# A change to a kernel

A Trainium2 kernel in raw Bass. Each change is traced through the code before it is run; then its result is given, and at the end why.

## The inputs

From the reference program:

~~~python
kernel_name = 'mk_adaln_d1_jaxref_r8_c5f8dd'
~~~

The reference program's inputs, by name, type and shape:

~~~text
L0_attn_x: float32 [8, 256, 128]
L0_attn_Wq: float32 [128, 64]
L0_attn_Wk: float32 [128, 64]
L0_attn_Wv: float32 [128, 64]
L0_attn_Wo: float32 [64, 128]
L0_attn_bo: float32 [128]
L0_attn_Wg: float32 [128, 1]
L0_attn_bg: float32 [1]
L0_attn_decay_param: float32 [1]
L0_ffn_gate_w: float32 [8, 128]
L0_ffn_shared_gate: float32 [256, 128]
L0_ffn_shared_up: float32 [256, 128]
L0_ffn_shared_down: float32 [128, 256]
L0_ffn_r_gate: float32 [8, 256, 128]
L0_ffn_r_up: float32 [8, 256, 128]
L0_ffn_r_down: float32 [8, 128, 256]
L0_c: float32 [8, 128]
L0_wmod: float32 [128, 768]
~~~

## The kernel

This version passes the check below. Parts that the changes do not touch are left out, as marked.

~~~python
from contextlib import ExitStack
import concourse.bass as bass
from concourse import mybir
F32 = mybir.dt.float32
BF16 = mybir.dt.bfloat16
I32 = mybir.dt.int32
ACT = mybir.ActivationFunctionType
ALU = mybir.AluOpType
AX_X = mybir.AxisListType.X
P = 128
B, L, D = 8, 256, 128
M = 64
F, E = 256, 8
FB = F // P
TPB = L // P
NT = B * TPB
NV = NT + E - 1
ROW = 2 * D + 1
G, TG = 4, NT // 4
BG = B // G
RING = 4
OG = -(-(NV + 4) // RING)
CHUNKS = [(0, 1), (1, 2), (2, 4), (4, 8), (8, 12), (12, 16)]
GATE_BANK, UP_BANK = (0, 2, 5), (1, 3, 4)
CHUNK_BANK = (4, 5, 6, 4, 5, 6)
EPS = 1e-5
DECAY_MIN, DECAY_MAX = 0.9, 0.999
ds = bass.ds
def adaln_block(nc, x, proj, row, c, modin, w_gu, w_down, out):
    sorted_rows = nc.dram_tensor("sorted_rows", (NT * P, ROW), F32).ap()
    gate_rows = nc.dram_tensor("gate_rows", (2, B, D), F32).ap()
    with ExitStack() as ctx:
        def sb(name, shape, dt=F32):
            return ctx.enter_context(nc.sbuf_tensor(name, shape, dt))
        def sem(name):
            return ctx.enter_context(nc.semaphore(name))
        bank = [ctx.enter_context(nc.psum_tensor(f"bank{i}", [P, 512], F32)) for i in range(8)]
        x_all = sb("x_all", [P, NT, D])
        projs = sb("projs", [M, 4 * D])
        rowb = sb("rowb", [P, D + 2])
        c_in = sb("c_in", [P, B])
        mods = sb("mods", [P, 6 * D + 1 + E])
        wgu = sb("wgu", [P, (E + 1) * 2 * F])
        wdn = sb("wdn", [P, (E + 1) * FB * D])
        c_t = c_in[:]
        wmod = mods[:, 0:6 * D]
        wg_col = mods[:, 6 * D:1 + 6 * D]
        gate_w = mods[:, 1 + 6 * D:1 + 6 * D + E]
        onef = sb("onef", [P, 2 * P])
        ident = sb("ident", [P, 2 * P])
        upto_self = sb("upto_self", [P, P], BF16)
        oneb = sb("oneb", [P, P], BF16)
        rev_i = sb("rev_i", [P, E], I32)
        rev = sb("rev", [P, E])
        tile_end_i = sb("tile_end_i", [P, NT - 1], I32)
        tile_end = sb("tile_end", [P, NT - 1])
        before_i = sb("before_i", [P, NV], I32)
        before = sb("before", [P, NV])
        tiles_i = sb("tiles_i", [P, NT - 1], I32)
        tiles_f = sb("tiles_f", [P, NT - 1])
        row_i = sb("row_i", [P, E - 1], I32)
        row_f = sb("row_f", [P, E - 1])
        first0 = sb("first0", [P, E * NT])
        mhalf = sb("mhalf", [P, NT])
        eps = sb("eps", [P, TPB])
        sigs = sb("sigs", [P, 9])
        warm = sb("warm", [P, 1])
        siluc = sb("siluc", [P, 8])
        decay = sb("decay", [P, 1])
        decay_pow = sb("decay_pow", [P, 3 * P])
        shsc = sb("shsc", [P, 4, B])
        gneg = sb("gneg", [B, D])
        gabs = sb("gabs", [B, D])
        gsign = sb("gsign", [B, D])
        grow = sb("grow", [B, 2 * D])
        ga_all = sb("ga_all", [P, B, D])
        gb_all = sb("gb_all", [P, B, D])
        ga_first = sb("ga_first", [P, 2, D])
        gabo = sb("gabo", [P, B, D])
        a_sb = sb("a_sb", [P, D])
        wvo = sb("wvo", [P, D])
        wvog = sb("wvog", [P, B * (D + 2)])
        st1 = sb("st1", [P, NT, 6])
        mv1 = sb("mv1", [P, NT, 2])
        ve1 = sb("ve1", [P, NT])
        rstd1 = sb("rstd1", [P, NT])
        xn1 = [sb(f"xn1_{s}", [P, L]) for s in range(2)]
        h_t = [sb(f"h_t{s}", [P, L]) for s in range(2)]
        q_t = [sb(f"q_t{s}", [P, L]) for s in range(2)]
        gate = [sb(f"gate{s}", [P, TPB]) for s in range(2)]
        gate2 = [sb(f"gate2_{s}", [P, TPB]) for s in range(2)]
        vo = [sb(f"vo{s}", [P, L]) for s in range(2)]
        p_t = [sb(f"p_t{s}", [P, 3 * P]) for s in range(2)]
        st2 = [sb(f"st2_{s}", [P, TPB, 6]) for s in range(2)]
        mv2 = [sb(f"mv2_{s}", [P, TPB, 2]) for s in range(2)]
        ve2 = [sb(f"ve2_{s}", [P, TPB]) for s in range(2)]
        rstd2 = [sb(f"rstd2_{s}", [P, TPB]) for s in range(2)]
        xn2 = [sb(f"xn2_{s}", [P, L]) for s in range(2)]
        score = [sb(f"score{s}", [P, TPB]) for s in range(2)]
        xb = sb("xb", [P, B * L])
        x1 = sb("x1", [P, NT, D])
        h2_all = sb("h2_all", [P, B * L])
        pay = sb("pay", [P, NT, ROW])
        top = sb("top", [P, NT])
        eq = sb("eq", [P, NT, E])
        cand = sb("cand", [P, NT, E])
        best = sb("best", [P, NT])
        one_hot = sb("one_hot", [P, E, NT], BF16)
        upto = sb("upto", [P, E, NT])
        ends = sb("ends", [P, E])
        base = sb("base", [P, E])
        place = sb("place", [P, E, NT])
        pos = sb("pos", [P, NT], I32)
        ended = sb("ended", [P, NT - 1, E - 1])
        boundary = sb("boundary", [P, NT - 1])
        passed = sb("passed", [P, NV, NT - 1])
        tile = sb("tile", [P, NV])
        tile_start = sb("tile_start", [P, OG * RING])
        expert = sb("expert", [P, OG * RING])
        ends_row = sb("ends_row", [P, E - 1])
        behind = sb("behind", [P, NV, E - 1])
        owner = sb("owner", [P, NV])
        mask = sb("mask", [P, NV])
        offsets = sb("offsets", [P, OG, 2, RING], I32)
        weights_at = sb("weights_at", [P, NV + 1], I32)
        sum_at = sb("sum_at", [P, NV + 1], I32)
        sg = [sb(f"sg{f}", [P, 512]) for f in range(FB)]
        acts = [sb(f"acts{s}", [P, FB * 512]) for s in range(2)]
        shg = [sb(f"shg{s}", [P, 512]) for s in range(2)]
# ... lines 130 to 136 left out
        c_landed, row_in, proj_in = sem("c_landed"), sem("row_in"), sem("proj_in")
        mod_gate_in, mod_in = sem("mod_gate_in"), sem("mod_in")
        x_in = [sem(f"x_in{i}") for i in range(4)]
        shared_in, routed_in = sem("shared_in"), sem("routed_in")
        scattered = sem("scattered")
        base_out = sem("base_out")
        rows_in = [sem(f"rows_in{n}") for n in range(len(CHUNKS))]
        added = sem("added")
        const_step, const_ready = sem("const_step"), sem("const_ready")
        sig_ready, setup_step = sem("sig_ready"), sem("setup_step")
        silu_ready, mod_done, mod_ready = sem("silu_ready"), sem("mod_done"), sem("mod_ready")
        merge_done, merge_ready = sem("merge_done"), sem("merge_ready")
        grow_ready, ga_done, ga_ready = sem("grow_ready"), sem("ga_done"), sem("ga_ready")
        grow_out = [sem("ga_out"), sem("gb_out")]
        gab_in = [sem("ga_in"), sem("gb_all_in")]
        wg_ready, wvog_ready, gabo_ready = sem("wg_ready"), sem("wvog_ready"), sem("gabo_ready")
        decay_ready = sem("decay_ready")
        stat1_ready, ve1_ready, rstd1_ready = sem("stat1_ready"), sem("ve1_ready"), sem("rstd1_ready")
        xn1_ready, t1_done, h_ready = sem("xn1_ready"), sem("t1_done"), sem("h_ready")
        q_done, q_ready, vo_done, vo_ready = sem("q_done"), sem("q_ready"), sem("vo_done"), sem("vo_ready")
        gate_step, gate2_step = sem("gate_step"), sem("gate2_step")
        s_done, p_ready, y_done = sem("s_done"), sem("p_ready"), sem("y_done")
        xb_ready, x1_ready, st2_step = sem("xb_ready"), sem("x1_ready"), sem("st2_step")
        mv2_ready, ve2_step, rstd2_ready = sem("mv2_ready"), sem("ve2_step"), sem("rstd2_ready")
        xn2_ready, t2_done, h2_ready = sem("xn2_ready"), sem("t2_done"), sem("h2_ready")
        logit_done, top_ready, score_ready = sem("logit_done"), sem("top_ready"), sem("score_ready")
        t3_done, xs_ready, gb_in = sem("t3_done"), sem("xs_ready"), sem("gb_in")
        route_step, hot_ready, rank_done = sem("route_step"), sem("hot_ready"), sem("rank_done")
        pos_ready, visits_ready = sem("pos_ready"), sem("visits_ready")
        shgu_done, shsilu_ready, shact_ready = sem("shgu_done"), sem("shsilu_ready"), sem("shact_ready")
        shdown_done, shg_ready, base_ready = sem("shdown_done"), sem("shg_ready"), sem("base_ready")
        xr_done, xr_ready = sem("xr_done"), sem("xr_ready")
        w_ready, gu_done, silu_e_ready = sem("w_ready"), sem("gu_done"), sem("silu_e_ready")
        act_ready, down_done, sum_ready = sem("act_ready"), sem("down_done"), sem("sum_ready")
        y_ready = sem("y_ready")
        block = ctx.enter_context(nc.Block())
        x_tiles = x.rearrange("b (t p) d -> p (b t) d", p=P)
        out_tiles = out.rearrange("b (t p) d -> p (b t) d", p=P)
        out_rows = out.rearrange("b l d -> (b l) d")
        sorted_tiles = sorted_rows.rearrange("(j p) c -> p j c", p=P)
        SH = E * 2 * F
        SHD = E * FB * D
        @block.sync
        def _(sp):
            sp.dma_start(c_in[:], c).then_inc(c_landed, 16)
            sp.dma_start(mods[:, 0:2 * D], modin[:, 0:2 * D]).then_inc(mod_gate_in, 16)
            sp.dma_start(x_all[:, 0:4, :], x_tiles[:, 0:4, :]).then_inc(x_in[0], 16)
            sp.dma_start(mods[:, 2 * D:], modin[:, 2 * D:]).then_inc(mod_in, 16)
            for i in range(1, 4):
                sp.dma_start(x_all[:, 4 * i:4 * i + 4, :], x_tiles[:, 4 * i:4 * i + 4, :]).then_inc(x_in[i], 16)
            sp.dma_start(wgu[:, SH:], w_gu[:, SH:]).then_inc(shared_in, 16)
            sp.dma_start(wdn[:, SHD:], w_down[:, SHD:]).then_inc(shared_in, 16)
# ... lines 189 to 198 left out
            for t in range(TPB):
                sp.dma_start(pay[:, t:NT:TPB, D:2 * D], gb_all[:]).then_inc(gb_in, 16)
            def base(g):
                sp.wait_ge(base_ready, g + 1)
                sp.dma_start(out_tiles[:, g * TG:(g + 1) * TG, :], x1[:, g * TG:(g + 1) * TG, :]).then_inc(base_out, 16)
# ... lines 204 to 213 left out
        def _(pool):
            nc.gpsimd.memset(onef[:], 1.0).then_inc(const_step, 1)
            pool.wait_ge(const_step, 1)
            nc.gpsimd.affine_select(out=ident[:], in_=onef[:], compare_op=ALU.is_equal, fill=0.0, base=0,
                                    pattern=[[-1, 2 * P]], channel_multiplier=1)
            nc.gpsimd.memset(mhalf[:], -0.5)
            nc.gpsimd.memset(eps[:], EPS).then_inc(const_ready, 1)
            nc.gpsimd.memset(oneb[:], 1.0).then_inc(const_step, 1)
            nc.gpsimd.memset(upto_self[:], -1.0).then_inc(const_step, 1)
# ... lines 223 to 229 left out
            nc.gpsimd.iota(row_i[:], pattern=[[0, E - 1]], base=0, channel_multiplier=1)
            nc.gpsimd.iota(pay[:, :, 2 * D:ROW].bitcast(I32), pattern=[[P, NT]], base=0,
                           channel_multiplier=1)
            nc.gpsimd.memset(first0[:], 1.0).then_inc(const_step, 1)
# ... lines 234 to 242 left out
            nc.gpsimd.memset(sum_at[:], 0)
            nc.gpsimd.memset(expert[:], 0.0).then_inc(const_ready, 1)
            def rstd_first(part, lo, hi):
                pool.wait_ge(stat1_ready, part + 1)
                nc.gpsimd.tensor_scalar(ve1[:, lo:hi], mv1[:, lo:hi, 1], EPS, None, ALU.add).then_inc(ve1_ready, 1)
                pool.wait_ge(ve1_ready, part + 1)
                nc.gpsimd.tensor_tensor(rstd1[:, lo:hi], ve1[:, lo:hi], mhalf[:, lo:hi], ALU.pow).then_inc(rstd1_ready, 1)
            wv = wvog[:].rearrange("p (b n) -> p b n", b=B)
            def weights(b):
                if b < 2:
                    pool.wait_ge(ga_ready, 1)
                    ga = ga_first[:, b, :]
                else:
                    pool.wait_ge(gab_in[0], 16)
                    ga = ga_all[:, b, :]
                nc.gpsimd.tensor_tensor(wv[:, b, 0:D], ga, wvo[:], ALU.mult).then_inc(wvog_ready, 1)
            def residual(b):
                ga = ga_first[:, b, :] if b < 2 else ga_all[:, b, :]
                nc.gpsimd.tensor_tensor(gabo[:, b, :], ga, rowb[:, 0:D], ALU.mult).then_inc(gabo_ready, 1)
                pool.wait_ge(gabo_ready, b + 1)
                nc.gpsimd.tensor_tensor(
                    xb[:, b * L:(b + 1) * L].rearrange("p (t d) -> p t d", t=TPB), x_all[:, b * TPB:(b + 1) * TPB, :],
                    gabo[:, b:b + 1, :].to_broadcast([P, TPB, D]), ALU.add).then_inc(xb_ready, 1)
            def rstd(b):
                s = b % 2
                pool.wait_ge(mv2_ready, b + 1)
                nc.gpsimd.tensor_tensor(ve2[s][:], mv2[s][:, :, 1], eps[:, 0:TPB], ALU.add).then_inc(ve2_step, 1)
                pool.wait_ge(ve2_step, b + 1)
                nc.gpsimd.tensor_tensor(rstd2[s][:], ve2[s][:], mhalf[:, 0:TPB], ALU.pow).then_inc(rstd2_ready, 1)
            rstd_first(0, 0, 4)
            pool.wait_ge(mod_in, 16)
            nc.gpsimd.tensor_copy(wv[:, :, D], wg_col.to_broadcast([P, B])).then_inc(wg_ready, 1)
            pool.wait_ge(merge_ready, 1)
            weights(0)
            weights(1)
            pool.wait_ge(row_in, 16)
            for i in range(4):
                pool.wait_ge(x_in[i], 16)
            residual(0)
            rstd_first(1, 4, 8)
            weights(2)
            residual(1)
            rstd_first(2, 8, NT)
            rstd(0)
            for b in range(1, B):
                if b + 2 < B:
                    weights(b + 2)
                if b + 1 < B:
                    residual(b + 1)
                rstd(b)
            nc.gpsimd.memset(routed[:], 0.0).then_inc(const_ready, 1)
            pool.wait_ge(pos_ready, 1)
            pool.wait_ge(gb_in, 16 * TPB)
            for t in range(NT):
                if t == 0:
                    pool.wait_ge(xs_ready, B - 1)
                if t == NT - TPB:
                    pool.wait_ge(xs_ready, B)
                nc.gpsimd.indirect_dma_start(sorted_rows, bass.IndirectOffsetOnAxis(pos[:, t:t + 1], 0),
                                             pay[:, t, :], None).then_inc(scattered, 16)
            pool.wait_ge(base_out, 16 * G)
            for t in range(NT):
# ... lines 305 to 308 left out
        def _(act):
# ... lines 310 to 320 left out
            def h_out(b):
                act.wait_ge(t1_done, b + 1)
                if b >= 2:
                    act.wait_ge(s_done, b - 1)
                    act.wait_ge(vo_done, b - 1)
                nc.scalar.activation(h_t[b % 2][:], bank[0][:, 0:L], ACT.Identity, bias=shsc[:, 0, b:b + 1],
                                     scale=shsc[:, 1, b:b + 1]).then_inc(h_ready, 1)
            def h2_out(b):
                if b == 0:
                    act.wait_ge(mod_ready, 2)
                act.wait_ge(t2_done, b + 1)
                nc.scalar.activation(h2_all[:, b * L:(b + 1) * L], bank[5][:, 0:L], ACT.Identity,
                                     bias=shsc[:, 2, b:b + 1], scale=shsc[:, 3, b:b + 1]).then_inc(h2_ready, 1)
            def gate_out(b):
                act.wait_ge(vo_done, b + 1)
                nc.scalar.activation(gate[b % 2][:], bank[2][:].rearrange("p (t n) -> p t n", t=TPB)[:, :, D],
                                     ACT.Sigmoid, bias=rowb[:, D:D + 1]).then_inc(gate_step, 1)
            def q_out(b):
                act.wait_ge(q_done, b + 1)
                nc.scalar.copy(q_t[b % 2][:], bank[1][:, 0:L]).then_inc(q_ready, 1)
            def gate2_out(b):
                act.wait_ge(gate_step, b + 1)
                nc.scalar.activation(gate2[b % 2][:], gate[b % 2][:], ACT.Square).then_inc(gate2_step, 1)
            def score_out(b):
                act.wait_ge(top_ready, b + 1)
                nc.scalar.activation(score[b % 2][:], top[:, b * TPB:(b + 1) * TPB], ACT.Sigmoid).then_inc(score_ready, 1)
            def vo_out(b):
                s = b % 2
                act.wait_ge(gate2_step, b + 1)
                if b >= 2:
                    act.wait_ge(y_done, b - 1)
                for t in range(TPB):
                    last = nc.scalar.mul(vo[s][:, t * D:(t + 1) * D], bank[2][:, t * 256:t * 256 + D],
                                         gate2[s][:, t:t + 1])
                last.then_inc(vo_ready, 1)
            def xs_out(b):
                act.wait_ge(score_ready, b + 1)
                act.wait_ge(t3_done, b + 1)
                for t in range(TPB):
                    last = nc.scalar.mul(pay[:, b * TPB + t, 0:D], bank[7][:, t * D:(t + 1) * D],
                                         score[b % 2][:, t:t + 1])
                last.then_inc(xs_ready, 1)
            act.wait_ge(mod_ready, 1)
            for b in range(B + 3):
                if b == 0:
                    act.wait_ge(ga_done, 1)
                    nc.scalar.copy(ga_first[:].rearrange("p b d -> p (b d)"), bank[4][:, 0:2 * D]).then_inc(ga_ready, 1)
                if b < B:
                    h_out(b)
                if 4 <= b <= B:
                    xs_out(b - 4)
                if b >= 3:
                    h2_out(b - 3)
                if b > B:
                    xs_out(b - 4)
                if b < B:
                    gate_out(b)
                    q_out(b)
                    gate2_out(b)
                if b >= 3:
                    score_out(b - 3)
                if b < B:
                    vo_out(b)
            xs_out(B - 1)
            def shared_silu(h):
                act.wait_ge(shgu_done, h + 1)
                if h >= FB:
                    act.wait_ge(shact_ready, h - 1)
                nc.scalar.activation(sg[h % FB][:], bank[GATE_BANK[h % 3]][:], ACT.Silu).then_inc(shsilu_ready, 1)
            for h in range(G * FB):
                shared_silu(h)
            def rows_t_out(n):
                lo, hi = CHUNKS[n]
                act.wait_ge(xr_done, n + 1)
                nc.scalar.copy(xs_all[:, lo * P:hi * P], bank[CHUNK_BANK[n]][:, 0:(hi - lo) * P]).then_inc(xr_ready, 1)
            def load_weights_at(g):
                _, values = nc.values_load_multi_w_load_instructions(
                    weights_at[0:1, ds(g * RING, RING)], engines=(mybir.EngineType.Activation,),
                    min_val=0, max_val=(E - 1) * 2 * F, skip_runtime_bounds_check_because="an expert's weights' start")
                return values
            def weights_out(v, s, start):
                if not isinstance(v, int) or v >= RING:
                    act.wait_ge(gu_done, v - RING + 1)
                nc.scalar.copy(w_now[s][:], wgu[:, ds(start, 2 * F)]).then_inc(w_ready, 1)
            def silu_out(v, s):
                act.wait_ge(gu_done, v + 1)
                if not isinstance(v, int) or v >= 2:
                    act.wait_ge(act_ready, v - 1)
                nc.scalar.activation(sge[s][:], bank[s][:, 0:F], ACT.Silu).then_inc(silu_e_ready, 1)
# ... lines 410 to 428 left out
                    v = i * RING + (2 + k)
                    weights_out(v + 2, k, starts[k])
                    silu_out(v, k % 2)
            for v in range(2 + (NV - 4) // RING * RING, NV):
                if (v + 2) % RING == 0 and v + 2 < NV:
                    starts = load_weights_at((v + 2) // RING)
                if v + 2 < NV:
                    weights_out(v + 2, (v + 2) % RING, starts[(v + 2) % RING])
                silu_out(v, v % 2)
        @block.vector
        def _(dve):
            steps = [0]
            def chain(ins, signal=setup_step):
                steps[0] += 1
                ins.then_inc(signal, 1)
                dve.wait_ge(signal, steps[0])
            def stats1(lo, hi):
                for t in range(lo, hi):
                    if t % 4 == 0:
                        dve.wait_ge(x_in[t // 4], 16)
                    last = nc.vector.bn_stats(st1[:, t, :], x_all[:, t, :])
                chain(last)
                for t in range(lo, hi):
                    last = nc.vector.bn_aggr(mv1[:, t, :], st1[:, t, :])
                last.then_inc(stat1_ready, 1)
            logits = bank[6][:, 0:NT * E].rearrange("p (t e) -> p t e", t=NT)
            def choose(lo, hi):
                n = hi - lo
                if lo == 0:
                    dve.wait_ge(const_ready, 2)
                dve.wait_ge(top_ready, hi // TPB)
                chain(nc.vector.tensor_tensor(eq[:, lo:hi, :], logits[:, lo:hi, :],
                                              top[:, lo:hi].unsqueeze(2).to_broadcast([P, n, E]), ALU.is_equal))
                chain(nc.vector.tensor_tensor(cand[:, lo:hi, :], eq[:, lo:hi, :], rev[:].unsqueeze(1).to_broadcast([P, n, E]), ALU.mult))
                chain(nc.vector.tensor_reduce(best[:, lo:hi], cand[:, lo:hi, :], AX_X, ALU.max))
                nc.vector.tensor_tensor(one_hot[:, :, lo:hi].rearrange("p e t -> p t e"), cand[:, lo:hi, :],
                                        best[:, lo:hi].unsqueeze(2).to_broadcast([P, n, E]),
                                        ALU.is_equal).then_inc(hot_ready, 1)
            dve.wait_ge(sig_ready, 1)
            nc.vector.tensor_tensor(siluc[:], sigs[:, 0:8], c_t, ALU.mult).then_inc(silu_ready, 1)
            stats1(0, 4)
            def gate_rows_out(h):
                dve.wait_ge(mod_done, 1)
                graw = bank[6][0:B, h * D:(h + 1) * D]
                nc.vector.tensor_scalar(gsign[:], graw, 0.0, 0.5, ALU.is_ge, ALU.subtract)
                chain(nc.vector.tensor_scalar(gneg[:], graw, -2.0, None, ALU.mult))
                chain(nc.vector.scalar_tensor_tensor(out=gabs[:], in0=graw, scalar=2.0, in1=gneg[:], op0=ALU.mult,
                                                     op1=ALU.max))
                ins = nc.vector.scalar_tensor_tensor(out=grow[:, h * D:(h + 1) * D], in0=gabs[:], scalar=0.5,
                                                     in1=gsign[:], op0=ALU.max, op1=ALU.mult)
                ins.then_inc(grow_ready, 1)
                return ins
            def norm1(b):
                s = b % 2
                dve.wait_ge(rstd1_ready, min(b // 2 + 1, 3))
                if b >= 2:
                    dve.wait_ge(t1_done, b - 1)
                for t in range(TPB):
                    g = b * TPB + t
                    last = nc.vector.tensor_scalar(xn1[s][:, t * D:(t + 1) * D], x_all[:, g, :], mv1[:, g, 0:1],
                                                   rstd1[:, g:g + 1], ALU.subtract, ALU.mult)
                last.then_inc(xn1_ready, 1)
            def norm2(b):
                s = b % 2
                dve.wait_ge(rstd2_ready, b + 1)
                if b >= 2:
                    dve.wait_ge(t2_done, b - 1)
                for t in range(TPB):
                    last = nc.vector.tensor_scalar(xn2[s][:, t * D:(t + 1) * D], x1[:, b * TPB + t, :],
                                                   mv2[s][:, t, 0:1], rstd2[s][:, t:t + 1], ALU.subtract, ALU.mult)
                last.then_inc(xn2_ready, 1)
            def masked(b):
                dve.wait_ge(s_done, b + 1)
                if b >= 2:
                    dve.wait_ge(y_done, b - 1)
                nc.vector.tensor_tensor(p_t[b % 2][:], bank[3][:, 0:3 * P], decay_pow[:], ALU.mult).then_inc(p_ready, 1)
            def top_logit(b):
                dve.wait_ge(logit_done, b + 1)
                nc.vector.tensor_reduce(top[:, b * TPB:(b + 1) * TPB], bank[6][:, b * TPB * E:(b + 1) * TPB * E].rearrange(
                    "p (t e) -> p t e", t=TPB), AX_X, ALU.max).then_inc(top_ready, 1)
            def attended(b):
                s = b % 2
                dve.wait_ge(y_done, b + 1)
                dve.wait_ge(xb_ready, b + 1)
                nc.vector.tensor_tensor(x1[:, b * TPB:(b + 1) * TPB, :], bank[4][:, 0:L].rearrange("p (t d) -> p t d", t=TPB),
                                        xb[:, b * L:(b + 1) * L].rearrange("p (t d) -> p t d", t=TPB), ALU.add
                                        ).then_inc(x1_ready, 1)
            def stats2(b):
                s = b % 2
                dve.wait_ge(x1_ready, b + 1)
                for t in range(TPB):
                    last = nc.vector.bn_stats(st2[s][:, t, :], x1[:, b * TPB + t, :])
                last.then_inc(st2_step, 1)
            def moments2(b):
                s = b % 2
                dve.wait_ge(st2_step, b + 1)
                for t in range(TPB):
                    last = nc.vector.bn_aggr(mv2[s][:, t, :], st2[s][:, t, :])
                last.then_inc(mv2_ready, 1)
            def modulation_out(h):
                dve.wait_ge(mod_done, 2 + h)
                mod_t = bank[(1, 7)[h]][:, 2 * h * B:(2 * h + 2) * B].rearrange("p (k b) -> p k b", k=2)
                nc.vector.tensor_copy(shsc[:, 2 * h, :], mod_t[:, 0, :])
                nc.vector.tensor_scalar(shsc[:, 2 * h + 1, :], mod_t[:, 1, :], 1.0, None, ALU.add).then_inc(mod_ready, 1)
            gate_rows_out(0)
# ... lines 534 to 540 left out
            chain(nc.vector.tensor_scalar(decay[:], sigs[:, 8:9], DECAY_MAX - DECAY_MIN, DECAY_MIN, ALU.mult, ALU.add))
            dve.wait_ge(const_ready, 1)
            chain(nc.vector.tensor_tensor_scan(decay_pow[:, 0:2 * P], decay[:].to_broadcast([P, 2 * P]), ident[:], 0.0,
                                               ALU.mult, ALU.add))
            chain(nc.vector.tensor_copy(decay_pow[:, 2 * P:3 * P], decay_pow[:, 0:P]))
# ... lines 546 to 573 left out
            with nc.allow_low_precision(reason="whole numbers below 2^24"):
                nc.vector.tensor_reduce(pos[:], place[:].rearrange("p e t -> p t e"), AX_X, ALU.add).then_inc(pos_ready, 1)
            def visits():
                chain(nc.vector.tensor_tensor(ended[:], ends[:, 0:E - 1].unsqueeze(1).to_broadcast([P, NT - 1, E - 1]),
                                              tile_end[:].unsqueeze(2).to_broadcast([P, NT - 1, E - 1]), ALU.is_le))
                chain(nc.vector.tensor_reduce(boundary[:], ended[:], AX_X, ALU.add))
                chain(nc.vector.tensor_tensor(boundary[:], boundary[:], tiles_f[:], ALU.add))
                chain(nc.vector.tensor_tensor(passed[:], boundary[:].unsqueeze(1).to_broadcast([P, NV, NT - 1]),
                                              before[:].unsqueeze(2).to_broadcast([P, NV, NT - 1]), ALU.is_le))
                chain(nc.vector.tensor_reduce(tile[:], passed[:], AX_X, ALU.add))
                nc.vector.scalar_tensor_tensor(out=expert[:, 4:NV + 4], in0=before[:], scalar=1.0, in1=tile[:],
                                               op0=ALU.add, op1=ALU.subtract)
# ... lines 586 to 592 left out
                chain(nc.vector.tensor_tensor(behind[:], ends_row[:].unsqueeze(1).to_broadcast([P, NV, E - 1]),
                                              tile_start[:, 2:NV + 2].unsqueeze(2).to_broadcast([P, NV, E - 1]), ALU.is_le))
                chain(nc.vector.tensor_reduce(owner[:], behind[:], AX_X, ALU.add))
                nc.vector.tensor_tensor(mask[:], owner[:], expert[:, 4:NV + 4], ALU.is_equal).then_inc(visits_ready, 1)
            def shared_act(h):
                g = h // FB
                dve.wait_ge(shsilu_ready, h + 1)
                if g >= 2:
                    dve.wait_ge(shdown_done, g - 1)
                nc.vector.tensor_tensor(acts[g % 2][:, (h % FB) * 512:(h % FB + 1) * 512], bank[UP_BANK[h % 3]][:],
                                        sg[h % FB][:], ALU.mult).then_inc(shact_ready, 1)
            def shared_out(g):
                s = g % 2
                dve.wait_ge(shdown_done, g + 1)
                gb = gb_all[:, g * BG:(g + 1) * BG, :]
                nc.vector.tensor_tensor(
                    shg[s][:].rearrange("p (b t d) -> p b t d", b=BG, t=TPB),
                    bank[6 + s][:].rearrange("p (b t d) -> p b t d", b=BG, t=TPB),
                    gb.unsqueeze(2).to_broadcast([P, BG, TPB, D]), ALU.mult).then_inc(shg_ready, 1)
                dve.wait_ge(shg_ready, g + 1)
                nc.vector.tensor_tensor(x1[:, g * TG:(g + 1) * TG, :], x1[:, g * TG:(g + 1) * TG, :],
                                        shg[s][:].rearrange("p (t d) -> p t d", t=TG), ALU.add).then_inc(base_ready, 1)
# ... lines 615 to 624 left out
            def act_out(v, s):
                dve.wait_ge(silu_e_ready, v + 1)
                if not isinstance(v, int) or v >= 2:
                    dve.wait_ge(down_done, v - 1)
                nc.vector.tensor_tensor(acte[s][:], bank[s][:, F:2 * F], sge[s][:], ALU.mult).then_inc(act_ready, 1)
            def load_places(g):
                _, values = nc.values_load_multi_w_load_instructions(
                    sum_at[0:1, ds(g * RING, RING)], engines=(mybir.EngineType.DVE,),
                    min_val=0, max_val=(NT - 1) * D, skip_runtime_bounds_check_because="a tile's start")
                return values
            def sum_out(v, s, place):
                dve.wait_ge(down_done, v + 1)
                if not isinstance(v, int) or v >= 1:
                    dve.wait_ge(sum_ready, v)
                nc.vector.scalar_tensor_tensor(out=routed[:, ds(place, D)], in0=bank[2 + s][:, 0:D],
                                               scalar=mask[:, ds(v, 1)], in1=routed[:, ds(place, D)],
                                               op0=ALU.mult, op1=ALU.add).then_inc(sum_ready, 1)
            def y_out(t):
                if isinstance(t, int) and t == 0:
                    for n in range(len(CHUNKS)):
                        dve.wait_ge(rows_in[n], 16)
                dve.wait_ge(sum_ready, t + E)
                nc.vector.tensor_tensor(y[:, ds(t, 1), :].rearrange("p a d -> p (a d)"), routed[:, ds(t * D, D)],
                                        rows[:, ds(t, 1), D:2 * D].rearrange("p a d -> p (a d)"),
                                        ALU.mult).then_inc(y_ready, 1)
            FIRST = E + 2
            act_out(0, 0)
            act_out(1, 1)
            dve.wait_ge(visits_ready, 1)
            dve.wait_ge(const_ready, 3)
            for v in range(2, 2 + 2 * RING):
                if (v - 2) % RING == 0:
                    sums = load_places((v - 2) // RING)
                act_out(v, v % 2)
                sum_out(v - 2, v % 2, sums[(v - 2) % RING])
            with dve.Fori(2, (NV - 2) // RING) as i:
                for k in range(RING):
                    v = i * RING + (2 + k)
                    act_out(v, k % 2)
                    if k == 0:
                        sums = load_places(i)
                    y_out(i * RING + (2 + k - FIRST))
                    sum_out(v - 2, k % 2, sums[k])
            for v in range(2 + (NV - 2) // RING * RING, NV + 2):
                if v < NV:
                    act_out(v, v % 2)
                    y_out(v - FIRST)
                if (v - 2) % RING == 0:
                    sums = load_places((v - 2) // RING)
                sum_out(v - 2, v % 2, sums[(v - 2) % RING])
                y_out(v - FIRST + 1)
        @block.tensor
        def _(pe):
            pe.wait_ge(mod_gate_in, 16)
            pe.wait_ge(silu_ready, 1)
            nc.tensor.matmul(bank[6][0:B, 0:2 * D], siluc[:], wmod[:, 0:2 * D], start=True, stop=True).then_inc(mod_done, 1)
            pe.wait_ge(proj_in, 16)
            nc.tensor.matmul(bank[3][:, 0:D], projs[:, 0:D], projs[:, D:2 * D], start=True, stop=True)
            nc.tensor.matmul(bank[3][:, D:2 * D], projs[:, 2 * D:3 * D], projs[:, 3 * D:4 * D], start=True,
                             stop=True).then_inc(merge_done, 1)
            pe.wait_ge(mod_in, 16)
            def modulation(n):
                for m in (n, n + 1):
                    last = nc.tensor.matmul(bank[(1, 7)[n // 2]][:, m * B:(m + 1) * B], wmod[:, (2 + m) * D:(3 + m) * D],
                                            siluc[:], start=True, stop=True)
                last.then_inc(mod_done, 1)
            modulation(0)
            def t1(b):
                pe.wait_ge(xn1_ready, b + 1)
                if b >= 1:
                    pe.wait_ge(h_ready, b)
                for t in range(TPB):
                    last = nc.tensor.transpose(bank[0][:, t * P:(t + 1) * P], xn1[b % 2][:, t * D:(t + 1) * D], ident[:, 0:P])
                last.then_inc(t1_done, 1)
            def project(b):
                s = b % 2
                pe.wait_ge(h_ready, b + 1)
                pe.wait_ge(wvog_ready, b + 1)
                if b >= 1:
                    pe.wait_ge(vo_ready, b)
                    pe.wait_ge(q_ready, b)
                for t in range(TPB):
                    last = nc.tensor.matmul(bank[2][:, t * 256:t * 256 + D + 1], h_t[s][:, t * P:(t + 1) * P],
                                            wvog[:, b * (D + 2):b * (D + 2) + D + 1], start=True, stop=True)
                last.then_inc(vo_done, 1)
                nc.tensor.matmul(bank[1][:, 0:L], a_sb[:], h_t[s][:], start=True, stop=True).then_inc(q_done, 1)
            def scores(b):
                s = b % 2
                pe.wait_ge(q_ready, b + 1)
                if b >= 1:
                    pe.wait_ge(p_ready, b)
                nc.tensor.matmul(bank[3][:, 0:L], h_t[s][:, 0:P], q_t[s][:], start=True, stop=True)
                nc.tensor.matmul(bank[3][:, L:L + P], h_t[s][:, P:L], q_t[s][:, P:L], start=True, stop=True).then_inc(s_done, 1)
            def attend(b):
                s = b % 2
                pe.wait_ge(p_ready, b + 1)
                pe.wait_ge(vo_ready, b + 1)
                if b >= 1:
                    pe.wait_ge(x1_ready, b)
                else:
                    pe.wait_ge(ga_ready, 1)
                nc.tensor.matmul(bank[4][:, 0:D], p_t[s][:, 0:P], vo[s][:, 0:D], start=True, stop=True)
                nc.tensor.matmul(bank[4][:, D:2 * D], p_t[s][:, P:2 * P], vo[s][:, 0:D], start=True, stop=False)
                nc.tensor.matmul(bank[4][:, D:2 * D], p_t[s][:, 2 * P:3 * P], vo[s][:, D:2 * D], start=False,
                                 stop=True).then_inc(y_done, 1)
            def t2(b):
                pe.wait_ge(xn2_ready, b + 1)
                if b >= 1:
                    pe.wait_ge(h2_ready, b)
                for t in range(TPB):
                    last = nc.tensor.transpose(bank[5][:, t * P:(t + 1) * P], xn2[b % 2][:, t * D:(t + 1) * D], ident[:, 0:P])
                last.then_inc(t2_done, 1)
            def router(b):
                pe.wait_ge(h2_ready, b + 1)
                if b >= 1:
                    pe.wait_ge(top_ready, b)
                if b == B - 1:
                    pe.wait_ge(hot_ready, 1)
                for g in range(b * TPB, (b + 1) * TPB):
                    last = nc.tensor.matmul(bank[6][:, g * E:(g + 1) * E], h2_all[:, g * P:(g + 1) * P], gate_w,
                                            start=True, stop=True)
                last.then_inc(logit_done, 1)
                if b >= 1:
                    pe.wait_ge(xs_ready, b)
                for t in range(TPB):
                    g = b * TPB + t
                    last = nc.tensor.transpose(bank[7][:, t * D:(t + 1) * D], h2_all[:, g * P:(g + 1) * P], ident[:, 0:P])
                last.then_inc(t3_done, 1)
            pe.wait_ge(const_ready, 1)
            def shared_up(h, u):
                g, f = h // FB, h % FB
                return nc.tensor.matmul(bank[(GATE_BANK, UP_BANK)[u][h % 3]][:],
                                        wgu[:, SH + u * F + f * P:SH + u * F + (f + 1) * P],
                                        h2_all[:, g * 512:(g + 1) * 512], start=True, stop=True)
            pe.wait_ge(grow_ready, 1)
            for b in range(2):
                last = nc.tensor.matmul(bank[4][:, b * D:(b + 1) * D], ident[0:B, b:b + 1].to_broadcast([B, P]),
                                        grow[:, 0:D], start=True, stop=True)
            last.then_inc(ga_done, 1)
            t1(0)
            modulation(2)
            pe.wait_ge(merge_ready, 1)
            pe.wait_ge(wg_ready, 1)
            for b in range(B + 3):
                if b < B and b > 0:
                    t1(b)
                if 0 <= b - 1 < B:
                    scores(b - 1)
                if b >= 3:
                    t2(b - 3)
                if b < B:
                    project(b)
                if b == B:
                    pe.wait_ge(shared_in, 32)
                    shared_up(0, 0)
                if b == B + 1:
                    shared_up(0, 1).then_inc(shgu_done, 1)
                if b == B + 2:
                    shared_up(1, 0)
                if b >= 3:
                    router(b - 3)
                if 0 <= b - 1 < B:
                    attend(b - 1)
            shared_up(1, 1).then_inc(shgu_done, 1)
            pe.wait_ge(hot_ready, 2)
            hot = one_hot[:].rearrange("p e t -> p (e t)")
            nc.tensor.matmul(bank[6][:, 0:NT * E], upto_self[:], hot, start=True, stop=True)
            nc.tensor.matmul(bank[6][:, NT * E:2 * NT * E], oneb[:], hot, start=True, stop=True).then_inc(rank_done, 1)
            def shared_half(h):
                if h >= 3:
                    pe.wait_ge(shact_ready, h - 2)
                shared_up(h, 0)
                shared_up(h, 1).then_inc(shgu_done, 1)
            def shared_down(g):
                pe.wait_ge(shact_ready, g * FB + FB)
                if g == 0:
                    pe.wait_ge(pos_ready, 1)
                if g == 1:
                    pe.wait_ge(xs_ready, B)
                if g >= 2:
                    pe.wait_ge(base_ready, g - 1)
                for t in range(TG):
                    for f in range(FB):
                        last = nc.tensor.matmul(bank[6 + g % 2][:, t * D:(t + 1) * D],
                                                acts[g % 2][:, f * 512 + t * P:f * 512 + (t + 1) * P],
                                                wdn[:, SHD + f * D:SHD + (f + 1) * D], start=(f == 0), stop=(f == FB - 1))
                last.then_inc(shdown_done, 1)
            for g in range(G):
                if g + 1 < G:
                    shared_half(2 * g + 2)
                shared_down(g)
# ... lines 816 to 819 left out
            def t_rows(n):
                lo, hi = CHUNKS[n]
                pe.wait_ge(rows_in[n], 16)
                if n == 2:
                    pe.wait_ge(base_ready, G)
                if n >= 3:
                    pe.wait_ge(xr_ready, n - 2)
                for t in range(lo, hi):
                    last = nc.tensor.transpose(bank[CHUNK_BANK[n]][:, (t - lo) * P:(t - lo + 1) * P], rows[:, t, 0:D],
                                               ident[:, 0:P])
                last.then_inc(xr_done, 1)
            def gate_up(v, s, k, chunks, start):
                pe.wait_ge(w_ready, v + 1)
                pe.wait_ge(xr_ready, chunks)
                if not isinstance(v, int) or v >= 2:
                    pe.wait_ge(act_ready, v - 1)
                for n in range(2 * FB):
                    last = nc.tensor.matmul(bank[s][:, n * P:(n + 1) * P], w_now[k][:, n * P:(n + 1) * P],
                                            xs_all[:, ds(start, P)], start=True, stop=True)
                last.then_inc(gu_done, 1)
            def down(v, s, start):
                pe.wait_ge(act_ready, v + 1)
                if not isinstance(v, int) or v >= 2:
                    pe.wait_ge(sum_ready, v - 1)
                for f in range(FB):
                    last = nc.tensor.matmul(bank[2 + s][:, 0:D], acte[s][:, f * P:(f + 1) * P],
                                            wdn[:, ds(start + f * D, D)], start=(f == 0), stop=(f == FB - 1))
                last.then_inc(down_done, 1)
            def load_offsets(g):
                _, values = nc.values_load_multi_w_load_instructions(
                    offsets[0:1, ds(g, 1), :, :].rearrange("p a u k -> p (a u k)"), engines=(mybir.EngineType.PE,),
                    min_val=0, max_val=(NT - 1) * P,
                    skip_runtime_bounds_check_because="a count of at most NT - 1 or E - 1 ends")
                return (values[0:RING], [v.with_bounds(min_val=0, max_val=(E - 1) * FB * D) for v in values[RING:2 * RING]])
# ... lines 854 to 865 left out
            LOOPS = (NV - 2 - RING) // (2 * RING)
# ... lines 867 to 879 left out
def kernel(**inputs):
# ... lines 881 to 890 left out
    arrays = {
# ... lines 892 to 894 left out
        "c": a["L0_c"].T,
        "modin": np.concatenate([wmod[:, k * D:(k + 1) * D] for k in (2, 5, 0, 1, 3, 4)] + [ a[at + "Wg"], a[ff + "gate_w"].T], axis=1),
        "w_gu": np.concatenate([gates, ups], axis=1).transpose(2, 0, 1).reshape(D, -1),
        "w_down": downs.transpose(0, 2, 1).reshape(E + 1, FB, P, D).transpose(2, 0, 1, 3).reshape(P, -1),
# ... lines 899 to 901 left out
    args = [nc.dram_tensor(k, v.shape, mb.dt.from_np(v.dtype), kind="ExternalInput").ap() for k, v in arrays.items()]
    out = nc.dram_tensor("out", (B, L, D), F32, kind="ExternalOutput").ap()
# ... lines 904 to 906 left out
~~~

## The check

Each version is built for the chip and then run in the instruction-level simulator with its race detector on. The run must end, and the outputs must be finite and agree with the reference within bounds. A version can fail by a data race, a semaphore race, a deadlock, NaN or inf, wrong values, a read of memory that it has not written, or a refusal by the build. The simulator fills memory that was never written with NaN and refuses most reads of bytes that still belong to an earlier tile.

## Change 1, to the kernel above

~~~diff
--- before.py
+++ after.py
@@ -48,6 +48,7 @@
         gate_w = mods[:, 1 + 6 * D:1 + 6 * D + E]
         onef = sb("onef", [P, 2 * P])
         ident = sb("ident", [P, 2 * P])
+        ident_gate = sb("ident_gate", [P, P + E])
         upto_self = sb("upto_self", [P, P], BF16)
         oneb = sb("oneb", [P, P], BF16)
         rev_i = sb("rev_i", [P, E], I32)
@@ -101,6 +102,7 @@
         x1 = sb("x1", [P, NT, D])
         h2_all = sb("h2_all", [P, B * L])
         pay = sb("pay", [P, NT, ROW])
+        logits = sb("logits", [P, NT, E])
         top = sb("top", [P, NT])
         eq = sb("eq", [P, NT, E])
         cand = sb("cand", [P, NT, E])
@@ -159,8 +161,9 @@
         xb_ready, x1_ready, st2_step = sem("xb_ready"), sem("x1_ready"), sem("st2_step")
         mv2_ready, ve2_step, rstd2_ready = sem("mv2_ready"), sem("ve2_step"), sem("rstd2_ready")
         xn2_ready, t2_done, h2_ready = sem("xn2_ready"), sem("t2_done"), sem("h2_ready")
+        id_gate_ready, logit_step = sem("id_gate_ready"), sem("logit_step")
         logit_done, top_ready, score_ready = sem("logit_done"), sem("top_ready"), sem("score_ready")
-        t3_done, xs_ready, gb_in = sem("t3_done"), sem("xs_ready"), sem("gb_in")
+        xs_ready, gb_in = sem("xs_ready"), sem("gb_in")
         route_step, hot_ready, rank_done = sem("route_step"), sem("hot_ready"), sem("rank_done")
         pos_ready, visits_ready = sem("pos_ready"), sem("visits_ready")
         shgu_done, shsilu_ready, shact_ready = sem("shgu_done"), sem("shsilu_ready"), sem("shact_ready")
@@ -272,6 +275,8 @@
             rstd_first(0, 0, 4)
             pool.wait_ge(mod_in, 16)
             nc.gpsimd.tensor_copy(wv[:, :, D], wg_col.to_broadcast([P, B])).then_inc(wg_ready, 1)
+            nc.gpsimd.tensor_copy(ident_gate[:, 0:P], ident[:, 0:P])
+            nc.gpsimd.tensor_copy(ident_gate[:, P:P + E], gate_w).then_inc(id_gate_ready, 1)
             pool.wait_ge(merge_ready, 1)
             weights(0)
             weights(1)
@@ -355,9 +360,8 @@
                 last.then_inc(vo_ready, 1)
             def xs_out(b):
                 act.wait_ge(score_ready, b + 1)
-                act.wait_ge(t3_done, b + 1)
                 for t in range(TPB):
-                    last = nc.scalar.mul(pay[:, b * TPB + t, 0:D], bank[7][:, t * D:(t + 1) * D],
+                    last = nc.scalar.mul(pay[:, b * TPB + t, 0:D], bank[6 + b % 2][:, t * 256:t * 256 + D],
                                          score[b % 2][:, t:t + 1])
                 last.then_inc(xs_ready, 1)
             act.wait_ge(mod_ready, 1)
@@ -451,7 +455,6 @@
                 for t in range(lo, hi):
                     last = nc.vector.bn_aggr(mv1[:, t, :], st1[:, t, :])
                 last.then_inc(stat1_ready, 1)
-            logits = bank[6][:, 0:NT * E].rearrange("p (t e) -> p t e", t=NT)
             def choose(lo, hi):
                 n = hi - lo
                 if lo == 0:
@@ -504,8 +507,9 @@
                 nc.vector.tensor_tensor(p_t[b % 2][:], bank[3][:, 0:3 * P], decay_pow[:], ALU.mult).then_inc(p_ready, 1)
             def top_logit(b):
                 dve.wait_ge(logit_done, b + 1)
-                nc.vector.tensor_reduce(top[:, b * TPB:(b + 1) * TPB], bank[6][:, b * TPB * E:(b + 1) * TPB * E].rearrange(
-                    "p (t e) -> p t e", t=TPB), AX_X, ALU.max).then_inc(top_ready, 1)
+                now = bank[6 + b % 2][:].rearrange("p (t n) -> p t n", t=TPB)[:, :, P:P + E]
+                nc.vector.tensor_copy(logits[:, b * TPB:(b + 1) * TPB, :], now).then_inc(logit_step, 1)
+                nc.vector.tensor_reduce(top[:, b * TPB:(b + 1) * TPB], now, AX_X, ALU.max).then_inc(top_ready, 1)
             def attended(b):
                 s = b % 2
                 dve.wait_ge(y_done, b + 1)
@@ -667,8 +671,8 @@
                     sum_out(v - 2, k % 2, sums[k])
             for v in range(2 + (NV - 2) // RING * RING, NV + 2):
                 if v < NV:
+                    y_out(v - FIRST)
                     act_out(v, v % 2)
-                    y_out(v - FIRST)
                 if (v - 2) % RING == 0:
                     sums = load_places((v - 2) // RING)
                 sum_out(v - 2, v % 2, sums[(v - 2) % RING])
@@ -736,21 +740,15 @@
                 last.then_inc(t2_done, 1)
             def router(b):
                 pe.wait_ge(h2_ready, b + 1)
-                if b >= 1:
-                    pe.wait_ge(top_ready, b)
-                if b == B - 1:
-                    pe.wait_ge(hot_ready, 1)
-                for g in range(b * TPB, (b + 1) * TPB):
-                    last = nc.tensor.matmul(bank[6][:, g * E:(g + 1) * E], h2_all[:, g * P:(g + 1) * P], gate_w,
-                                            start=True, stop=True)
-                last.then_inc(logit_done, 1)
-                if b >= 1:
-                    pe.wait_ge(xs_ready, b)
+                if b == 0:
+                    pe.wait_ge(id_gate_ready, 1)
+                if b >= 2:
+                    pe.wait_ge(xs_ready, b - 1)
                 for t in range(TPB):
                     g = b * TPB + t
-                    last = nc.tensor.transpose(bank[7][:, t * D:(t + 1) * D], h2_all[:, g * P:(g + 1) * P], ident[:, 0:P])
-                last.then_inc(t3_done, 1)
-            pe.wait_ge(const_ready, 1)
+                    last = nc.tensor.matmul(bank[6 + b % 2][:, t * 256:t * 256 + P + E], h2_all[:, g * P:(g + 1) * P],
+                                            ident_gate[:], start=True, stop=True)
+                last.then_inc(logit_done, 1)
             def shared_up(h, u):
                 g, f = h // FB, h % FB
                 return nc.tensor.matmul(bank[(GATE_BANK, UP_BANK)[u][h % 3]][:],
@@ -787,6 +785,7 @@
                     attend(b - 1)
             shared_up(1, 1).then_inc(shgu_done, 1)
             pe.wait_ge(hot_ready, 2)
+            pe.wait_ge(xs_ready, B - 1)
             hot = one_hot[:].rearrange("p e t -> p (e t)")
             nc.tensor.matmul(bank[6][:, 0:NT * E], upto_self[:], hot, start=True, stop=True)
             nc.tensor.matmul(bank[6][:, NT * E:2 * NT * E], oneb[:], hot, start=True, stop=True).then_inc(rank_done, 1)
~~~

### Trace

1. Hunks in order.
- `ident_gate` [P, 136] F32 is added to SBUF.
- `logits` [P, NT, E] F32 is added to SBUF.
- Semaphores `id_gate_ready` and `logit_step` are added; `t3_done` is dropped.
- Pool gains two copies, `ident` and `gate_w` into `ident_gate`.
- `xs_out` drops the `t3_done` wait and reads `bank[6 + b % 2]` at columns `t * 256`.
- The DVE alias `logits` on bank 6 goes.
- `top_logit` copies the logits to SBUF, then reduces from PSUM.
- The tail swaps `y_out(v - FIRST)` and `act_out`.
- `router` becomes one matmul per tile with new waits. The `top_ready` and `hot_ready` waits go, and so does the PE line `pe.wait_ge(const_ready, 1)`.
- PE gains `pe.wait_ge(xs_ready, B - 1)` before the rank matmuls.

2. `ident_gate` producer. Pool writes `ident` by `affine_select` without a semaphore. Is the Pool read of `ident` ordered behind it? `rstd_first(0, 0, 4)` runs before the copies and waits `ve1_ready` 1, which a Pool instruction issued after `affine_select` raises. Each Q7 core takes its share in order and an instruction completes when all eight cores are done, so that wait covers `ident`. `gate_w` is in `mods[:, 2 * D:]`, and `pool.wait_ge(mod_in, 16)` precedes the copy. The second copy's `id_gate_ready` covers the first by the same per-core order. PE waits for it at b = 0. Both copies are SBUF to SBUF, legal for Pool. This closes.

3. Router arithmetic. lhsT is `h2_all[:, g * P:(g + 1) * P]`, [128 features, 128 tokens]; rhs is [I | gate], [128, 136]. The output is transposed h2 in columns 0:128 and logits in 128:136. For t = 1 the columns are 256:392. Both fit in one 512-column bank, and each matmul is a complete group with disjoint columns, so the second `start=True` clears bits but loses no sum. `xs_out` reads `t * 256:t * 256 + D`. `top_logit` rearranges to n = 256 and takes 128:136. Indices agree.

4. Bank reuse, first trips. router(0) writes bank 6 and router(1) bank 7. Bank 7 held the modulation result of `modulation(2)`. `h2_out(0)` waits `mod_ready` 2, which DVE raises after reading bank 7, and router(1) waits `h2_ready` 2. Ordered. Bank 6 held the gate rows. DVE's reading of half 0 ends before `grow_ready` 1. The call for half 1 is not in the printed part, so its place cannot be stated.

5. Bank reuse, middle and last. router(4) waits `xs_ready` 3, so xs_out(2) has finished with bank 6. xs_out(2) waited `score_ready` 3, behind `top_ready` 3, so DVE's two reads ended too. router(7) waits `xs_ready` 6, after xs_out(5) on bank 7. Can ACT and DVE meet in a bank? xs_out(b) starts only after `top_ready` b + 1; the next DVE read of that bank is top_logit(b + 2), behind router(b + 2), behind `xs_ready` b + 1. They do not meet.

6. Does the new wait cycle? In PE iteration b, router(b - 3) needs `xs_ready` b - 4, supplied by xs_out(b - 5) in ACT iteration b - 1. For b = 10 that is xs_out(5), issued at ACT iteration 9. Its input came from router(5) at PE iteration 8. No cycle.

7. Rank matmuls. They write bank 6 columns 0:256. The last router user is b = 6; `xs_ready` 7 means xs_out(6) is done, and xs_out(7) reads bank 7. `hot_ready` 2 orders `choose`. Bank 7 is next written by shared_down(1), behind `xs_ready` 8. This closes with `pe.wait_ge(xs_ready, B - 1)`.

8. `logits` in SBUF. The copy raises `logit_step`, which nobody waits for. Does `choose` read stale bytes? `choose` waits `top_ready` hi // TPB, raised by the reduce issued after the copy. VectorE is a strict FIFO and a following op starts only after the earlier pipeline flush, so completion of the later reduce covers the copy. The two adjacent DVE instructions only share a read of PSUM. The removed `hot_ready` 1 wait protected bank 6 from router(7) while `choose` read it; `choose` now reads SBUF, written and read by DVE alone, so it is not needed.

9. Tail swap. NV = 23, so the tail is v = 22, 23, 24. The loop ends at v = 21 with sum_out(19), making `sum_ready` 20. y_out(12) waits 12 + 8 = 20, already issued. act_out(22) then follows. After sum_out(20), y_out(13) waits 21. For v = 23, sum_out(21) gives 22 and y_out(14) waits 22; the last is y_out(15) waiting 23. No wait points forward. This closes.

10. The removed `pe.wait_ge(const_ready, 1)`. PE still reads `ident` in the pair `matmul(bank[4]..., ident[0:B, b:b + 1].to_broadcast([B, P]), grow[:, 0:D], ...)`, then in `t1(0)`. What orders Pool's `affine_select` before the first read? PE's earlier waits are `mod_gate_in` and `proj_in` and `mod_in` (DMA increments), `silu_ready` 1 and `grow_ready` 1 (DVE).

11. Follow the DVE chain. `silu_ready` follows `sig_ready` 1 only. `stats1(0, 4)` waits `x_in[0]` and its own chain. `gate_rows_out(0)` waits `mod_done` 1, from PE, and its own chain, then raises `grow_ready`. DVE's own `dve.wait_ge(const_ready, 1)` comes later, before the decay scan. No Pool increment is in this chain. The one open branch is ACT's code that raises `sig_ready`, left out. The sigmoids it feeds use `c` and a row value, neither produced by Pool, but a wait there cannot be excluded.

12. Could later waits help? t1(0) waits `xn1_ready` 1, behind `rstd1_ready` from Pool after `ident`, so t1 is covered. `id_gate_ready` and `wg_ready` come after the ga matmuls. Only those two matmuls lack the order. The engines are independent and synchronize only through semaphores, as the Trainium skill's architecture page states, so Pool's early issue proves nothing.

13. Space and names. SBUF grows by 544 + 512 bytes per partition; the total cannot be formed with buffers left out. All printed `t3_done` uses are gone. Both tensors are written before their first read.

14. Weighing. The bank rotation, rank wait, logits copy and tail swap all close. The fault left is that Pool's write of `ident` is unordered with PE's first read in the ga broadcast, on the printed lines and on every schedule in the happens-before sense. If the values landed in time the numbers would be right, so the race detector is what should speak. The forecast is a data race, short only of an unseen wait ahead of `sig_ready`.

Verdict before the run: it fails with a data race (chance of passing: 20 in 100).

### Result

The version failed with a data race.

~~~text
RaceCondition: Single-core race (core 0)
READ(ident) without proper synchronization with prior op WRITE(ident) which is Pool instruction #7, but this READ is only synchronized with Pool instructions through #5.
Prior Instruction I-95 :  PL TensorScalarAffineSelect wait:S[const_step]>=1 out=[dt.float32@ident_set:[[256, 128], [1, 256]]] in=[R[Pool_zero], dt.float32@onef_set:[[256, 128], [1, 256]]] base=0 pattern=[[-1, 256]] channel_multiplier=1 compare_op=AluOpType.is_equal fill_value=nan 
Current Instruction I-1406 :  PE Matmult wait:S[grow_ready]>=1 out=[dt.float32@bank4_set:[[512, 128], [1, 128]]] in=[dt.float32@grow_set:[[256, 8], [1, 128]], dt.float32@ident_set:[[256, 8], [0, 128]]] start_tensor_calc=True stop_tensor_calc=True tile_size=(32, 128) tile_position=(0, 0) 
~~~

## Trying a fix

Steps 10 to 12 found this fault. The message's WRITE(ident) is Pool instruction #7, the `affine_select`; its reader I-1406 is the `bank[4]` broadcast matmul behind `grow_ready` 1, synchronized only through Pool #5. The deleted `pe.wait_ge(const_ready, 1)` supplied the missing order.

~~~diff
--- before.py
+++ after.py
@@ -755,4 +755,5 @@
                                         wgu[:, SH + u * F + f * P:SH + u * F + (f + 1) * P],
                                         h2_all[:, g * 512:(g + 1) * 512], start=True, stop=True)
+            pe.wait_ge(const_ready, 1)
             pe.wait_ge(grow_ready, 1)
             for b in range(2):
~~~

The first `const_ready` increment sits on the `eps` memset, after `affine_select` on Pool and before any Pool wait on PE, so it orders `ident` without a cycle. Later increments come from Pool too, after the counted one. No space is added. The remaining risk is a hidden race: the router now writes bank 6 columns 128:136, where gate-row half 1 lay, and its reader likely sits in left-out lines ahead of the batch loop. Chance of passing: 90 in 100.

The patched version passed the check.

The run confirms that the restored wait closes the reported race with the rest of change 1 kept; the patched version was not run on a chip. The patch cures the fault and gives up only the deletion of that wait. The line's old place ahead of `def shared_up(h, u)` would emit the same order. The forecast's reader of gate-row half 1 is a guess at left-out lines, marked as likely.

## Why change 1 failed

The rule is the Trainium skill's: engines run independently and order only through semaphores. Before the change, PE's wait for `const_ready` 1 protected both ga matmuls, because that increment comes behind Pool's write of `ident`. A chip has the same unordered pair and may read an unfinished `ident`, which would spoil `ga_first`; whether Pool would in practice finish first is not run.

The trace in hindsight. The forecast of the trace was right. Steps 10 to 12 decided it. Step 11 left one doubt, an unseen wait before `sig_ready`; the message settles it, since whatever lies there reaches no later than Pool #5. That step rested on left-out lines, and so did the placing of the second gate half in step 4. Step 8 is overstated: "a following op starts only after the earlier pipeline flush". The Trainium skill's page on VectorE says that a next op that is not held starts earlier and that the DRAIN is no data-visibility fence. The conclusion of step 8 stands without that clause: the reduce comes between the copy and `choose`, which waits for the reduce's `top_ready`, and the same page says that one intervening op or a semaphore removes the stale read.

To carry over. When a wait is deleted, list every remaining access that the wait ordered, on that engine and on engines that wait for its later increments, not only the one that the change moved, and show for each that another wait, an explicit drain or a barrier at or before it leads back to the producer.
